# A change to a kernel

A Trainium2 kernel in raw Bass. Each change is traced through the code before it is run; then its result is given, and at the end why.

## The inputs

From the reference program:

~~~python
kernel_name = 'mk_cond_resid_d2_seqx_r4_a6ac93'
_drawn_inputs = setup_inputs
def setup_inputs(seed: int=0):
    np.random.seed(seed)
    _w = jnp.asarray
    def _rec_inputs():
        import jax
        import jax.numpy as jnp
        _rk = jax.random.key(seed)
        x = -0.000125 + 0.9999 * jax.random.normal(jax.random.fold_in(_rk, 1), (2, 1024, 256), jnp.float32)
        _lenS = 1024 - jax.random.randint(jax.random.fold_in(_rk, 7), (2,), 0, max(1, 1024 // 4) + 1, jnp.int32)
        _lenS2 = 1024 - jax.random.randint(jax.random.fold_in(_rk, 8), (2,), 0, max(1, 1024 // 4) + 1, jnp.int32)
        cond_1024 = 0.00513981 + 1.0024 * jax.random.normal(jax.random.fold_in(_rk, 11), (2, 256), jnp.float32)
        return (x, cond_1024)
    x, cond_1024 = _rec_inputs()
    def _L0_cond_setup():
        import jax, jax.numpy as jnp
        import numpy as np
        IN_FEATURES = 256
        OUT_FEATURES = 256
        BATCH = 32
        SEQ = 256
        EPS = 1e-08
        key = jax.random.key(seed)
        k1, k2, k3 = jax.random.split(key, 3)
        Efou = jax.random.normal(k1, (BATCH, SEQ, IN_FEATURES), dtype=jnp.float32)
        y = jax.random.normal(k2, (BATCH, IN_FEATURES), dtype=jnp.float32)
        weight = jax.random.normal(k3, (IN_FEATURES, OUT_FEATURES), dtype=jnp.float32)
        return {'Efou': Efou, 'y': y, 'weight': weight}
    _L0_cond_all = _L0_cond_setup()
    _L0_cond_in = {k: v for k, v in _L0_cond_all.items() if k in ('weight',)}
    del _L0_cond_all
    def _L1_cond_setup():
        import jax, jax.numpy as jnp
        import numpy as np
        import math
        N, T, D, H = (64, 128, 256, 256)
        key = jax.random.key(seed)
        k1, k2, k3, k4 = jax.random.split(key, 4)
        x = jax.random.normal(k1, (N, T, D), dtype=jnp.float32)
        h0 = jax.random.normal(k2, (N, H), dtype=jnp.float32)
        Wx = jax.random.normal(k3, (D, 4 * H), dtype=jnp.float32) / math.sqrt(D)
        Wh = jax.random.normal(k4, (H, 4 * H), dtype=jnp.float32) / math.sqrt(H)
        b = jnp.zeros((4 * H,), dtype=jnp.float32)
        return {'x': x, 'h0': h0, 'Wx': Wx, 'Wh': Wh, 'b': b}
    _L1_cond_all = _L1_cond_setup()
    _L1_cond_in = {k: v for k, v in _L1_cond_all.items() if k in ('Wx', 'Wh', 'b')}
    del _L1_cond_all
    return {'x': x, 'cond_1024': cond_1024, 'L0_cond_weight': _L0_cond_in['weight'], 'L1_cond_Wx': _L1_cond_in['Wx'], 'L1_cond_Wh': _L1_cond_in['Wh'], 'L1_cond_b': _L1_cond_in['b']}
def setup_inputs(seed=0):
    import zlib
    import numpy as np
    out = dict(_drawn_inputs(seed))
    spreads = {'L1_cond_b': (0.0, 0.355)}
    factors = {}
    for name, (base, spread) in spreads.items():
        noise = np.random.default_rng([zlib.crc32(name.encode()), seed]).standard_normal(out[name].shape)
        drawn = base * np.exp(spread * noise) if base else spread * noise
        out[name] = jnp.asarray(drawn.astype(out[name].dtype))
    for name, factor in factors.items():
        out[name] = (out[name] * factor).astype(out[name].dtype)
    return out
~~~

## The kernel

This version passes the check below. Parts that the changes do not touch are left out, as marked.

~~~python
from contextlib import ExitStack
import concourse.bass as bass
from concourse import mybir
F32 = mybir.dt.float32
F16 = mybir.dt.float16
BF16 = mybir.dt.bfloat16
U32 = mybir.dt.uint32
ALU = mybir.AluOpType
ACT = mybir.ActivationFunctionType
AX = mybir.AxisListType
P = 128
BANK = 512
# ... lines 13 to 18 stand in the diff
EXPONENT = 0x7F800000
GATE_I, GATE_F, GATE_O, GATE_G = range(4)
I_BANK, G_SUM, F_BANK, O_BANK, G_BANK, FO_SUM, CELL, O_REST = range(8)
BANK_OF_GATE = (I_BANK, F_BANK, O_BANK, G_BANK)
def cond_resid_lstm(nc, x, cond, w, wx, wh, bias, out):
    B, T, D = x.shape
    K = D // P
    M = wx.shape[1] // P
# ... lines 27 to 36 stand in the diff
        def sem(name):
            return ctx.enter_context(nc.semaphore(name))
        x_rows = sb("x_rows", [P, B * NT, D])
        w_sb = sb("w_sb", [P, K, D])
        wx_sb = sb("wx_sb", [P, K, G * D])
        wh_sb = sb("wh_sb", [P, K, G * D])
        small_rows = sb("small_rows", [NSMALL, P])
        ident = sb("ident", [P, P])
        ident_b = sb("ident_b", [P, P], BF16)
        ones_row = sb("ones_row", [1, P])
        small = sb("small", [P, NSMALL])
        ys = sb("ys", [P, B, K])
        ys2 = sb("ys2", [P, B, K])
        w2 = sb("w2", [P, K, D])
        wy = sb("wy", [P, B, K, D])
        var = sb("var", [P, CB])
        root = sb("root", [P, CB])
        d0 = sb("d0", [P, CB])
        d_tmp = sb("d_tmp", [P, 3, CB])
        d_sb = sb("d_sb", [P, CB])
        wmax = sb("wmax", [P, 1])
        wmax1 = sb("wmax1", [1, 2])
        scales_row = sb("scales_row", [1, 2])
        scales = sb("scales", [P, 2])
        w_scale = sb("w_scale", [P, 1])
        bias_s = sb("bias_s", [P, M])
        h0wh = sb("h0wh", [P, M, B])
        xt = sb("xt", [P, K, B, T])
        xw = sb("xw", [P, M, B, T])
        wh_s = sb("wh_s", [P, K, G * D])
        wh_p = sb("wh_p", [P, 2, K, G * D], F16)
        ring = sb("ring", [P, UNROLL, G, 3, CB], BF16)
        rest = sb("rest", [P, M * B, HALF])
        hring = sb("hring", [P, UNROLL, CB])
        sig_f = sb("sig_f", [P, CB])
        scan_in = sb("scan_in", [P, 6 * CB + 2 + 2])
        scan_a = scan_in[:, 0:3 * CB].rearrange("p (c s) -> p c s", s=3)
        scan_b = scan_in[:, 3 * CB + 2:6 * CB + 2].rearrange("p (c s) -> p c s", s=3)
        sig_ig = scan_in[:, 2:6 * CB + 2].rearrange("p (h c s) -> p h c s", h=2, s=3)[:, :, :, 0]
        scan_h = sb("scan_h", [P, CB, 3])
        h_parts = sb("h_parts", [P, 2, CB, 3], F16)
        y_tile = sb("y_tile", [P, K * B, P])
        y_rows = sb("y_rows", [P, B, D])
        psum = ctx.enter_context(nc.psum_tensor("psum", [P, 8, BANK], F32))
        banks = [psum[:, i, :] for i in range(8)]
        pre_f = banks[FO_SUM][:, 0:CB]
        pre_o = banks[FO_SUM][:, CB:CB + B]
# ... lines 84 to 89 stand in the diff
        s_zero, s_ident, s_identb, s_ones = sem("s_zero"), sem("s_ident"), sem("s_identb"), sem("s_ones")
        s_filled = sem("s_filled")
        s_act, s_dve = sem("s_act"), sem("s_dve")
        s_ys2, s_w2, s_wy = sem("s_ys2"), sem("s_w2"), sem("s_wy")
        s_wh2, s_wx2 = sem("s_wh2"), sem("s_wx2")
        s_wmax, s_scales = sem("s_wmax"), sem("s_scales")
        s_chain = sem("s_chain")
        s_bias, s_var, s_whs = sem("s_bias"), sem("s_var"), sem("s_whs")
        s_wh_hi, s_wh_lo, s_start = sem("s_wh_hi"), sem("s_wh_lo"), sem("s_start")
        s_table = sem("s_table")
        s_pool = sem("s_pool")
        ring_full, ring_used = sem("ring_full"), sem("ring_used")
        hring_saved, pool_seen = sem("hring_saved"), sem("pool_seen")
        h_hi, h_lo, h_all = sem("h_hi"), sem("h_lo"), sem("h_all")
        f_mm, g_mm = sem("f_mm"), sem("g_mm")
        o0_mm, o_mm = sem("o0_mm"), sem("o_mm")
        f_sum, o0_sum = sem("f_sum"), sem("o0_sum")
# ... lines 107 to 123 stand in the diff
        def read_out(g):
            who = groups[g][1]
            return (s_act if who == "act" else s_dve), sum(1 for _, e in groups[:g + 1] if e == who)
        def last_read(kind, n=None):
            found = {}
            for g, (what, who) in enumerate(groups):
                if what[0] == kind and (n is None or what[3] == n):
                    found[who] = read_out(g)
            return list(found.values())
        block = ctx.enter_context(nc.Block())
        @block.sync
        def _(sp):
            sp.dma_start(small_rows[0:B * K, :], cond.rearrange("b (k p) -> (b k) p", p=P)).then_inc(s_small, 16)
            sp.dma_start(small_rows[B * K:NSMALL, :], bias.rearrange("(m p) -> m p", p=P)).then_inc(s_small, 16)
            sp.dma_start(wh_sb[:, :, :], wh.rearrange("(k p) o -> p k o", p=P)).then_inc(s_wh, 16)
            tiles = BANK // P
            for n in range(NB):
                for b in range(B):
                    sp.dma_start(x_rows[:, b * NT + n * tiles:b * NT + (n + 1) * tiles, :],
                                 x[b, n * BANK:(n + 1) * BANK].rearrange("(n p) d -> p n d", p=P)).then_inc(s_x[b][n], 16)
            sp.dma_start(wx_sb[:, :, :], wx.rearrange("(k p) o -> p k o", p=P)).then_inc(s_wx, 16)
            def store(n):
                sp.dma_start(out[:, n * P:(n + 1) * P, :].rearrange("b t d -> t b d"), y_rows[:, :, :]).then_inc(s_out, 16)
            for n in range(NT - 1):
                sp.wait_ge(y_read, B * K * (n + 1))
                store(n)
            for b in range(B):
                sp.wait_ge(y_act, b + 1)
                sp.wait_ge(y_dve, b + 1)
                sp.dma_start(out[b, (NT - 1) * P:T, :], y_rows[:, b, :]).then_inc(s_out, 16)
            sp.wait_ge(s_out, 16 * (1 + NT - 1 + B))
        @block.gpsimd
        def _(pool):
# ... lines 157 to 162 left out
            nc.gpsimd.tensor_copy(ident_b[:, :], ident[:, :]).then_inc(s_identb, 1)
            xw_t = xw[:, :, :, :].rearrange("p m b t -> p (m b) t")
            xt_t = xt[:, :, :, :].rearrange("p k b t -> p (k b) t")
            def parts(half, part):
                return ring[:, half * HALF:(half + 1) * HALF, :, part, :].rearrange("p s g c -> p g c s")
            def by_gate(ap):
                return ap.rearrange("p (g c) s -> p g c s", g=G)
            def settle():
                pool.wait_ge(s_pool, 1)
                pool.sem_inc(s_pool, -1)
            def split(half, t0):
                src = by_gate(xw_t[:, :, bass.ds(t0, HALF)])
                res = by_gate(rest[:, :, :])
                nc.gpsimd.tensor_copy(parts(half, 0), src).then_inc(s_pool, 1)
                settle()
                nc.gpsimd.tensor_tensor(res, src, parts(half, 0), ALU.subtract).then_inc(s_pool, 1)
                settle()
                nc.gpsimd.tensor_copy(parts(half, 1), res).then_inc(s_pool, 1)
                settle()
                nc.gpsimd.tensor_tensor(parts(half, 2), res, parts(half, 1), ALU.subtract).then_inc(ring_full, 1)
            def save(half, t0):
                now = xt_t[:, :, bass.ds(t0, HALF)]
                nc.gpsimd.tensor_tensor(now, now, hring[:, half * HALF:(half + 1) * HALF, :].rearrange("p s c -> p c s"),
                                        ALU.add).then_inc(hring_saved, 1)
            nc.gpsimd.memset(rest[:, 0, 0:1], 0.0).then_inc(hring_saved, 2)
            pool.wait_ge(s_wx, 16)
            nc.gpsimd.tensor_scalar(wx_sb[:, :, GATE_G * D:G * D], wx_sb[:, :, GATE_G * D:G * D], 2.0, None, ALU.mult).then_inc(s_wx2, 1)
# ... lines 190 to 202 stand in the diff
                    pool.wait_ge(ring_used, 1)
                    pool.sem_inc(ring_used, -1)
                    split(half, t + UNROLL + half * HALF)
                    pool.wait_ge(h_all, t + (half + 1) * HALF)
# ... lines 207 to 221 stand in the diff
                save(half, T - UNROLL + half * HALF)
        @block.tensor
        def _(pe):
            def start_group(what):
                g = order[what]
                if g >= 8:
                    pe.wait_ge(*read_out(g - 8))
                return banks[g % 8]
            def mm(out_, lhs, rhs, first, last):
                return nc.tensor.matmul(out_, lhs, rhs, start=first, stop=last, skip_group_check=True)
            pe.wait_ge(s_ident, 1)
            pe.wait_ge(s_small, 32)
            nc.tensor.transpose(start_group(("small",))[:, 0:NSMALL], small_rows[:, :],
                                ident[0:NSMALL, 0:NSMALL]).then_inc(s_filled, 1)
            bank = start_group(("var",))
            pe.wait_ge(s_ys2, 1)
            pe.wait_ge(s_w2, 1)
            for m in range(K):
                for k in range(K):
                    last = mm(bank[:, m * B:(m + 1) * B], w2[:, k, m * P:(m + 1) * P], ys2[:, :, k], m == 0 and k == 0, k == K - 1)
            last.then_inc(s_filled, 1)
            def transpose_x(n):
                for b in range(B):
                    pe.wait_ge(s_x[b][n], 16)
                    for k in range(K):
                        bank = start_group(("xt", b, k, n))
                        for j in range(BANK // P):
# ... lines 249 to 263 stand in the diff
            h0 = small[:, 0:B * K].rearrange("p (b k) -> p b k", k=K)
            for m in range(M):
                for k in range(K):
                    last = mm(bank[:, m * B:(m + 1) * B], wh_sb[:, k, m * P:(m + 1) * P], h0[:, :, k], m == 0 and k == 0, k == K - 1)
            last.then_inc(s_filled, 1)
            bank = start_group(("wmax",))
            pe.wait_ge(s_wmax, 1)
            nc.tensor.transpose(bank[0:1, 0:P], wmax[:, :], ident[:, :]).then_inc(s_filled, 1)
            transpose_x(0)
            bank = start_group(("scales",))
            pe.wait_ge(s_scales, 2)
            pe.wait_ge(s_ones, 1)
            mm(bank[:, 0:2], ones_row[:, :], scales_row[:, :], True, True).then_inc(s_filled, 1)
# ... lines 277 to 296 stand in the diff
            pe.wait_ge(s_identb, 1)
            def apart(gate, first, last):
                return banks[BANK_OF_GATE[gate]][:, 2 * B * first:2 * B * last].rearrange("p (c q b) -> p c q b", q=2, b=B)
            def together(bank, first, last):
                return banks[bank][:, B * first:B * last].rearrange("p (c b) -> p c b", b=B)
            def in_ring(gate, u, part, first, last):
                return ring[:, u, gate, part, B * first:B * last].rearrange("p (c b) -> p c b", b=B)
            def input_apart(gate, u, first, last):
                columns = apart(gate, first, last)
                mm(columns.rearrange("p c q b -> p q c b"), ident_b[:, :],
                   ring[:, u, gate, 0:2, B * first:B * last].rearrange("p q (c b) -> p q c b", b=B), True, True)
                return mm(columns[:, :, 0, :], ident_b[:, :], in_ring(gate, u, 2, first, last), False, True)
            def input_together(gate, bank, u, first, last):
                for part in range(3):
                    mm_ = mm(together(bank, first, last), ident_b[:, :], in_ring(gate, u, part, first, last), part == 0, True)
                return mm_
            def products(gate, bank, h_part, first, last):
                for c in range(first, last):
                    m = gate * K + c
                    for k in range(K):
                        for w_part in range(2):
                            mm_ = mm(together(bank, c, c + 1)[:, 0, :], wh_p[:, w_part, k, m * P:(m + 1) * P],
                                     h_parts[:, h_part, k * B:(k + 1) * B, 2], False, True)
                return mm_
            def products_apart(gate, first, last):
                for c in range(first, last):
                    m = gate * K + c
                    for k in range(K):
                        for w_part in range(2):
                            mm_ = mm(apart(gate, c, c + 1)[:, 0, :, :], wh_p[:, w_part, k, m * P:(m + 1) * P],
                                     h_parts[:, :, k * B:(k + 1) * B, 2], False, True)
# ... lines 328 to 337 stand in the diff
                    input_apart(GATE_F, u, 0, K)
                    input_apart(GATE_G, u, 0, K)
                    input_together(GATE_I, I_BANK, u, 0, K)
                    pe.wait_ge(o_act, t + u + 1)
                    input_apart(GATE_O, u, 0, 1)
                    last = input_together(GATE_O, O_REST, u, 1, K)
                    if u % HALF == HALF - 1:
                        last.then_inc(ring_used, 1)
                    pe.wait_ge(h_hi, t + u + 1)
# ... lines 347 to 371 stand in the diff
                    last = nc.tensor.transpose(banks[B * b + k][:, 0:P], xt[:, k, b, T - P:T], ident[:, :])
                last.then_inc(y_filled, 1)
        @block.vector
        def _(dve):
            chain = [0]
            def link(ins):
                chain[0] += 1
                ins.then_inc(s_chain, 1)
                dve.wait_ge(s_chain, chain[0])
            def group(what):
                dve.wait_ge(s_filled, order[what] + 1)
                return bank_of(what)
            dve.wait_ge(*read_out(order[("small",)]))
            link(nc.vector.tensor_scalar(ys[:, :, :], small[:, 0:B * K].rearrange("p (b k) -> p b k", k=K),
                                         1.0 / float(D) ** 0.5, None, ALU.mult))
            nc.vector.tensor_tensor(ys2[:, :, :], ys[:, :, :], ys[:, :, :], ALU.mult).then_inc(s_ys2, 1)
            dve.wait_ge(s_w, 16)
            nc.vector.tensor_tensor(w2[:, :, :], w_sb[:, :, :], w_sb[:, :, :], ALU.mult).then_inc(s_w2, 1)
            dve.wait_ge(s_wh, 16)
            nc.vector.tensor_scalar(wh_sb[:, :, GATE_G * D:G * D], wh_sb[:, :, GATE_G * D:G * D], 2.0, None, ALU.mult).then_inc(s_wh2, 1)
            nc.vector.tensor_scalar(small[:, B * K + GATE_G * K:NSMALL], small[:, B * K + GATE_G * K:NSMALL],
                                    2.0, None, ALU.mult).then_inc(s_wh2, 1)
            dve.wait_ge(s_wh2, 2)
            nc.vector.tensor_reduce(wmax[:, :], wh_sb[:, :, :], AX.XY, ALU.max, apply_absolute_value=True).then_inc(s_wmax, 1)
            for b in range(B):
                for k in range(K):
                    nc.vector.tensor_scalar(wy[:, b, k, :], w_sb[:, k, :], ys[:, b, k:k + 1], None, ALU.mult).then_inc(s_wy, 1)
            bank = group(("var",))
            nc.vector.tensor_scalar(var[:, :], bank[:, 0:CB], EPS, None, ALU.add).then_inc(s_dve, 1)
            def read_x(n):
# ... lines 402 to 416 stand in the diff
            link(nc.vector.reciprocal(d0[:, :], root[:, :]))
            link(nc.vector.tensor_tensor(d_tmp[:, 0, :], d0[:, :], d0[:, :], ALU.mult))
            link(nc.vector.tensor_tensor(d_tmp[:, 1, :], d_tmp[:, 0, :], var[:, :], ALU.mult))
            link(nc.vector.tensor_scalar(d_tmp[:, 2, :], d_tmp[:, 1, :], -0.5, 1.5, ALU.mult, ALU.add))
            link(nc.vector.tensor_tensor(d_sb[:, :], d_tmp[:, 2, :], d0[:, :], ALU.mult))
            bank = group(("wmax",))
            nc.vector.tensor_reduce(wmax1[:, 0:1], bank[0:1, 0:P], AX.X, ALU.max).then_inc(s_dve, 1)
            dve.wait_ge(*read_out(order[("wmax",)]))
            link(nc.vector.tensor_scalar(wmax1[:, 0:1], wmax1[:, 0:1], 4.0, None, ALU.max))
            link(nc.vector.tensor_scalar(wmax1[:, 0:1].bitcast(U32), wmax1[:, 0:1].bitcast(U32), EXPONENT, None, ALU.bitwise_and))
            link(nc.vector.tensor_scalar(wmax1[:, 1:2].bitcast(U32), wmax1[:, 0:1].bitcast(U32), EXPONENT, None, ALU.bitwise_xor))
            nc.vector.tensor_scalar(scales_row[:, 0:1], wmax1[:, 1:2], 2.0 ** (W_TOP - 1 + H_SCALE), None, ALU.mult).then_inc(s_scales, 1)
            nc.vector.tensor_scalar(scales_row[:, 1:2], wmax1[:, 0:1], 2.0 ** -(W_TOP + H_SCALE), None, ALU.mult).then_inc(s_scales, 1)
            read_x(0)
            bank = group(("scales",))
            nc.vector.tensor_copy(scales[:, :], bank[:, 0:2]).then_inc(s_dve, 1)
            dve.wait_ge(*read_out(order[("scales",)]))
            nc.vector.tensor_scalar(w_scale[:, :], scales[:, 0:1], 2.0 ** -H_SCALE, None, ALU.mult).then_inc(s_bias, 1)
# ... lines 435 to 442 stand in the diff
            link(nc.vector.memset(scan_h[:, :, :], 0.0))
# ... lines 444 to 462 stand in the diff
            def parts_of(gate, chunks):
                return banks[BANK_OF_GATE[gate]][:, 0:2 * B * chunks].rearrange("p (c q b) -> p c b q", b=B, q=2)
            def by_chunk(ap):
                return ap.rearrange("p (c b) -> p c b", b=B)
            def flat(ap):
                return ap.rearrange("p c s -> p (c s)")
            dve.sem_inc(f_sum, 1)
            dve.sem_inc(o0_sum, 1)
            with dve.Fori(0, T // UNROLL) as i:
                t = i * UNROLL
                for u in range(UNROLL):
                    step = dve.snap(t + u + 2)
                    both = dve.snap((t + u + 1) * 2)
                    dve.wait_ge(f_mm, step)
                    nc.vector.tensor_reduce(by_chunk(pre_f), parts_of(GATE_F, K), AX.X, ALU.add).then_inc(f_sum, 1)
                    dve.wait_ge(g_mm, step)
                    nc.vector.tensor_reduce(by_chunk(pre_g), parts_of(GATE_G, K), AX.X, ALU.add).then_inc(ig_in, 1)
                    dve.wait_ge(f_act, step)
                    nc.vector.tensor_tensor(scan_b[:, :, 2], sig_f[:, :], cell[:, :, 2], ALU.mult).then_inc(cell_in, 1)
                    dve.wait_ge(o0_mm, step)
                    nc.vector.tensor_reduce(by_chunk(pre_o), parts_of(GATE_O, 1), AX.X, ALU.add).then_inc(o0_sum, 1)
                    dve.wait_ge(cell_in, both)
                    nc.vector.tensor_tensor_scan(flat(cell), flat(scan_a), flat(scan_b),
                                                 0.0, ALU.mult, ALU.add).then_inc(c_done, 1)
                    dve.wait_ge(t_done, step)
                    nc.vector.scalar_tensor_tensor(out=h_parts[:, 0, :, 2], in0=scan_h[:, :, 1], scalar=2.0 ** H_SCALE,
                                                   in1=scan_h[:, :, 2], op0=ALU.mult, op1=ALU.mult).then_inc(h_hi, 1)
                    dve.wait_ge(h_hi, step)
                    nc.vector.tensor_tensor_scan(flat(h_parts[:, 1, :, :]), flat(scan_h[:, :, :]), flat(h_parts[:, 0, :, :]),
                                                 0.0, ALU.mult, ALU.subtract).then_inc(h_lo, 1)
                    if u % HALF == 0:
                        dve.wait_ge(hring_saved, 2 * i + u // HALF + 1)
                    nc.vector.tensor_tensor(hring[:, u, :], scan_h[:, :, 1], scan_h[:, :, 2], ALU.mult).then_inc(h_all, 1)
            dve.wait_ge(s_out, 16 * NT)
            for b in range(B):
                dve.wait_ge(y_filled, b + 1)
                nc.vector.tensor_copy(y_rows[:, b, 0:P], banks[B * b][:, 0:P]).then_inc(y_dve, 1)
        @block.scalar
        def _(act):
            act.dma_start(w_sb[:, :, :], w.rearrange("(k p) o -> p k o", p=P)).then_inc(s_w, 16)
            def group(what):
                act.wait_ge(s_filled, order[what] + 1)
                return bank_of(what)
            bank = group(("small",))
            nc.scalar.copy(small[:, :], bank[:, 0:NSMALL]).then_inc(s_act, 1)
            def read_x(n):
                for b in range(B):
                    bank = group(("xt", b, 1, n))
                    nc.scalar.copy(xt[:, 1, b, n * BANK:(n + 1) * BANK], bank[:, :]).then_inc(s_act, 1)
            def load_tables():
                nc.scalar.activation(sig_f[:, 0:1], scales[:, 0:1], ACT.Sigmoid).then_inc(s_table, 1)
                nc.scalar.activation(sig_f[:, 1:2], scales[:, 0:1], ACT.Tanh).then_inc(o_act, 1)
            act.wait_ge(*read_out(order[("var",)]))
            nc.scalar.activation(root[:, :], var[:, :], ACT.Sqrt).then_inc(s_var, 1)
            for n in range(NB):
                read_x(n)
            act.wait_ge(s_wh2, 1)
# ... lines 520 to 539 stand in the diff
                    step = act.snap(t + u + 2)
                    both = act.snap((t + u + 1) * 2)
                    act.wait_ge(f_sum, step)
                    nc.scalar.activation(sig_f[:, :], pre_f, ACT.Sigmoid, scale=unscale).then_inc(f_act, 1)
                    act.wait_ge(ig_in, both)
                    nc.scalar.activation(sig_ig, pre_ig, ACT.Sigmoid, scale=unscale).then_inc(cell_in, 1)
                    act.wait_ge(o0_sum, step)
                    nc.scalar.activation(scan_h[:, 0:B, 1], pre_o, ACT.Sigmoid, scale=unscale).then_inc(o0_act, 1)
                    act.wait_ge(o_mm, step)
# ... lines 549 to 566 stand in the diff
                nc.scalar.copy(y_rows[:, b, P:D], banks[B * b + 1][:, 0:P]).then_inc(y_act, 1)
_INS = ['x', 'cond_1024', 'L0_cond_weight', 'L1_cond_Wx', 'L1_cond_Wh', 'L1_cond_b']
_OUTS = [((2, 1024, 256), 'float32')]
def kernel(**inputs):
    import numpy as _np
    import concourse.bacc as _bacc
    from concourse import mybir as _mybir
    from concourse.bass_utils import run_bass_kernel_spmd as _run
    nc = _bacc.Bacc("TRN2", target_bir_lowering=False, num_devices=1)
    arrays, args = {}, []
    for name in _INS:
        a = _np.ascontiguousarray(inputs[name])
        arrays[f"in_{name}_dram"] = a
        args.append(nc.dram_tensor(f"in_{name}_dram", a.shape, _mybir.dt.from_np(a.dtype), kind="ExternalInput").ap())
    for i, (shape, dtype) in enumerate(_OUTS):
        dt = _mybir.dt.from_np(_np.dtype(dtype))
        args.append(nc.dram_tensor(f"out_{i}_dram", shape, dt, kind="ExternalOutput").ap())
    cond_resid_lstm(nc, *args)
    r = _run(nc, [arrays], core_ids=[0])
    got = tuple(r.results[0][f"out_{i}_dram"] for i in range(len(_OUTS)))
    return got[0]
~~~

## The check

Each version is built for the chip and then run in the instruction-level simulator with its race detector on. The run must end, and the outputs must be finite and agree with the reference within bounds. A version can fail by a data race, a semaphore race, a deadlock, NaN or inf, wrong values, a read of memory that it has not written, or a refusal by the build. The simulator fills memory that was never written with NaN and refuses most reads of bytes that still belong to an earlier tile.

## Change 1, to the kernel above

~~~diff
--- before.py
+++ after.py
@@ -13,6 +13,8 @@
 UNROLL = 8
 HALF = UNROLL // 2
 EPS = 1e-8
+LEAD = 128
+SPAN = 32
 TILE_STEP = 2
 H_SCALE = 12
 W_TOP = 14
@@ -27,10 +29,16 @@
     G = M // K
     CB = K * B
     NT = T // P
-    TI = P // UNROLL
+    NI = T // UNROLL
+    SPANS = (T - LEAD) // SPAN
+    SI = K * M // UNROLL
+    TI = P // UNROLL // 2
+    T0 = NI - NT * TI
     NB = T // BANK
     NSMALL = B * K + M
-    assert D == K * P and G == 4 and T % BANK == 0 and T % UNROLL == 0
+    assert D == K * P and G == 4 and T % BANK == 0 and T % UNROLL == 0 and T == LEAD + SPANS * SPAN and B * LEAD <= BANK
+    assert K == 2 and (SI + 1) * UNROLL <= LEAD and SI * UNROLL <= SPAN and SPANS * SI < T0
+    assert all((T0 + n * TI) * UNROLL >= (n + 1) * P for n in range(NT - 1))
     with ExitStack() as ctx:
         def sb(name, shape, dt=F32):
             return ctx.enter_context(nc.sbuf_tensor(name, shape, dt))
@@ -84,6 +92,7 @@
         pre_g = banks[G_SUM][:, 0:CB]
         pre_ig = psum[:, I_BANK:G_SUM + 1, 0:CB]
         turned = banks[G_SUM][:, BANK - P:BANK]
+        span_now = banks[G_SUM][:, BANK - B * SPAN:BANK].rearrange("p (b t) -> p b t", b=B)
         cell = banks[CELL][:, 0:3 * CB].rearrange("p (c s) -> p c s", s=3)
         s_x = [[sem(f"s_x{b}_{n}") for n in range(NB)] for b in range(B)]
         s_w, s_wx, s_wh, s_small = sem("s_w"), sem("s_wx"), sem("s_wh"), sem("s_small")
@@ -107,17 +116,21 @@
         ig_in = sem("ig_in")
         f_act, o0_act, o_act = sem("f_act"), sem("o0_act"), sem("o_act")
         cell_in, c_done, t_done = sem("cell_in"), sem("c_done"), sem("t_done")
+        span_mm, span_read = sem("span_mm"), sem("span_read")
         y_whole, y_turned, y_read = sem("y_whole"), sem("y_turned"), sem("y_read")
         y_filled, y_act, y_dve, s_out = sem("y_filled"), sem("y_act"), sem("y_dve"), sem("s_out")
-        def per_bank(kind, n):
-            return [((kind, b, k, n), "act" if kind == "xt" and k else "dve") for b in range(B) for k in range(K)]
+        def per_bank(kind, b, n):
+            return [((kind, b, k, n), "act" if kind == "xt" and k else "dve") for k in range(K)]
+        places = [(b, n) for n in range(NB) for b in range(B)]
         groups = [(("small",), "act"), (("var",), "dve"), (("h0wh",), "dve"), (("wmax",), "dve")]
-        groups += per_bank("xt", 0) + [(("scales",), "dve")]
-        for n in range(1, NB):
-            groups += per_bank("xt", n)
-        for n in range(NB):
-            groups += per_bank("x1", n)
-        groups += [(("xw", b, m, n), "act" if m % 2 else "dve") for n in range(NB) for b in range(B) for m in range(M)]
+        for b, n in places:
+            groups += per_bank("xt", b, n)
+            if (b, n) == places[B - 1]:
+                groups += [(("scales",), "dve")]
+        for b, n in places[:-1]:
+            groups += per_bank("x1", b, n)
+        groups += [(("xw", m), "act" if m % 2 else "dve") for m in range(M)]
+        groups += per_bank("x1", *places[-1])
         order = {what: g for g, (what, _) in enumerate(groups)}
         def bank_of(what):
             return banks[order[what] % 8]
@@ -190,13 +203,11 @@
             pool.wait_ge(s_whs, 1)
             pool.wait_ge(s_wh_hi, 1)
             nc.gpsimd.tensor_tensor(wh_p[:, 1, :, :], wh_s[:, :, :], wh_p[:, 0, :, :], ALU.subtract).then_inc(s_wh_lo, 1)
-            for s, v in last_read("xw", 0):
+            for s, v in last_read("xw"):
                 pool.wait_ge(s, v)
             pool.wait_ge(s_start, 1)
             split(0, 0)
             split(1, HALF)
-            for s, v in last_read("xw"):
-                pool.wait_ge(s, v)
             def iteration(i):
                 t = i * UNROLL
                 for half in range(2):
@@ -207,15 +218,24 @@
                     pool.sem_inc(pool_seen, 1)
                     save(half, t + half * HALF)
             pool.sem_inc(y_turned, 1)
+            with pool.Fori(0, SPANS) as n:
+                pool.wait_ge(span_read, n * M + 1)
+                pool.sem_inc(pool_seen, 1)
+                for part in range(SI):
+                    iteration(pool.snap(n * SI + part))
+            pool.wait_ge(span_read, SPANS * M + 1)
+            pool.sem_inc(pool_seen, 1)
+            with pool.Fori(SPANS * SI, T0) as i:
+                iteration(i)
             with pool.Fori(0, NT - 1) as n:
-                with pool.Fori(0, TI) as i:
-                    iteration(pool.snap(n * TI + i))
-                pool.wait_ge(hring_saved, n * (2 * TI) + (2 * TI + 2))
+                pool.wait_ge(hring_saved, n * (2 * TI) + (2 * T0 + 2))
                 pool.sem_inc(pool_seen, 1)
                 pool.wait_ge(y_turned, n * (B * K) + 1)
                 pool.sem_inc(pool_seen, 1)
                 nc.gpsimd.tensor_copy(y_tile[:, :, :], xt_t[:, :, bass.ds(n * P, P)]).then_inc(y_whole, 1)
-            with pool.Fori((NT - 1) * TI, T // UNROLL - 1) as i:
+                with pool.Fori(0, TI) as i:
+                    iteration(pool.snap(n * TI + i + T0))
+            with pool.Fori(NI - TI, NI - 1) as i:
                 iteration(i)
             for half in range(2):
                 pool.wait_ge(h_all, T - UNROLL + (half + 1) * HALF)
@@ -249,15 +269,14 @@
                             last = nc.tensor.transpose(bank[:, j * P:(j + 1) * P],
                                                        x_rows[:, b * NT + n * (BANK // P) + j, k * P:(k + 1) * P], ident[:, :])
                         last.then_inc(s_filled, 1)
-            def project_x(n):
+            def project_x(b, n):
                 for s, v in last_read("xt", n):
                     pe.wait_ge(s, v)
-                for b in range(B):
-                    for m in range(K):
-                        bank = start_group(("x1", b, m, n))
-                        for k in range(K):
-                            last = mm(bank[:, :], wy[:, b, k, m * P:(m + 1) * P], xt[:, k, b, n * BANK:(n + 1) * BANK], k == 0, k == K - 1)
-                        last.then_inc(s_filled, 1)
+                for m in range(K):
+                    bank = start_group(("x1", b, m, n))
+                    for k in range(K):
+                        last = mm(bank[:, :], wy[:, b, k, m * P:(m + 1) * P], xt[:, k, b, n * BANK:(n + 1) * BANK], k == 0, k == K - 1)
+                    last.then_inc(s_filled, 1)
             bank = start_group(("h0wh",))
             pe.wait_ge(s_wh2, 1)
             pe.wait_ge(*read_out(order[("small",)]))
@@ -277,20 +296,20 @@
             for n in range(1, NB):
                 transpose_x(n)
             pe.wait_ge(s_wy, B * K)
-            for n in range(NB):
-                project_x(n)
+            for b, n in places[:-1]:
+                project_x(b, n)
             pe.wait_ge(s_wx, 16)
             pe.wait_ge(s_wx2, 1)
-            for n in range(NB):
-                for s, v in last_read("x1", n):
-                    pe.wait_ge(s, v)
-                for b in range(B):
-                    for m in range(M):
-                        bank = start_group(("xw", b, m, n))
-                        for k in range(K):
-                            last = mm(bank[:, :], wx_sb[:, k, m * P:(m + 1) * P], xt[:, k, b, n * BANK:(n + 1) * BANK], k == 0, k == K - 1)
-                        last.then_inc(s_filled, 1)
-            for s, v in last_read("xw"):
+            for s, v in last_read("x1", 0):
+                pe.wait_ge(s, v)
+            for m in range(M):
+                bank = start_group(("xw", m))
+                for k in range(K):
+                    last = mm(bank[:, 0:B * LEAD].rearrange("p (b t) -> p b t", b=B), wx_sb[:, k, m * P:(m + 1) * P],
+                              xt[:, k, :, 0:LEAD], k == 0, k == K - 1)
+                last.then_inc(s_filled, 1)
+            project_x(*places[-1])
+            for s, v in last_read("xw") + last_read("x1"):
                 pe.wait_ge(s, v)
             pe.wait_ge(s_wh_hi, 1)
             pe.wait_ge(s_wh_lo, 1)
@@ -328,10 +347,13 @@
                 return mm_
             for gate_mm in (f_mm, g_mm, o0_mm, o_mm):
                 pe.sem_inc(gate_mm, 1)
-            def iteration(i, n=None):
+            def iteration(i, n=None, part_of_span=None):
                 t = i * UNROLL
+                tile = n is not None and part_of_span is None
                 for u in range(UNROLL):
                     part = u - TILE_STEP
+                    if part_of_span is not None:
+                        m, k = divmod(part_of_span * UNROLL + u, K)
                     if u % HALF == 0:
                         pe.wait_ge(ring_full, 2 * i + u // HALF + 1)
                     pe.wait_ge(c_done, t + u + 1)
@@ -347,25 +369,39 @@
                     products(GATE_I, I_BANK, 0, 0, K)
                     pe.wait_ge(h_lo, t + u + 1)
                     products_apart(GATE_F, 0, K).then_inc(f_mm, 1)
-                    if n is not None and 0 < part <= B * K:
-                        pe.wait_ge(y_read, n * (B * K) + (part - B * K))
+                    if tile and 0 < part <= B * K:
+                        pe.wait_ge(y_read, n * (B * K) + part)
+                    if part_of_span is not None and k == 0:
+                        pe.wait_ge(span_read, n * M + (m + 1))
                     products_apart(GATE_G, 0, K).then_inc(g_mm, 1)
                     products(GATE_I, I_BANK, 1, 0, K).then_inc(ig_in, 1)
                     products_apart(GATE_O, 0, 1).then_inc(o0_mm, 1)
                     products(GATE_O, O_REST, 0, 1, K)
                     products(GATE_O, O_REST, 1, 1, K).then_inc(o_mm, 1)
-                    if n is not None and 0 <= part < B * K:
+                    if part_of_span is not None:
+                        pe.wait_ge(cell_in, (t + u + 1) * 2)
+                        last = mm(span_now, wx_sb[:, k, m * P:(m + 1) * P], xt[:, k, :, bass.ds(n * SPAN + LEAD, SPAN)],
+                                  k == 0, k == K - 1)
+                        if k == K - 1:
+                            last.then_inc(span_mm, 1)
+                    if tile and 0 <= part < B * K:
                         b, k = divmod(part, K)
                         if part == 0:
-                            pe.wait_ge(y_whole, n)
+                            pe.wait_ge(y_whole, n + 1)
                         pe.wait_ge(cell_in, (t + u + 1) * 2)
                         nc.tensor.transpose(turned, y_tile[:, k * B + b, :], ident[:, :]).then_inc(y_turned, 1)
-            with pe.Fori(0, TI) as i:
+            with pe.Fori(0, SPANS) as n:
+                for part in range(SI):
+                    iteration(pe.snap(n * SI + part), n, part)
+            pe.wait_ge(span_read, SPANS * M + 1)
+            with pe.Fori(SPANS * SI, T0) as i:
                 iteration(i)
-            with pe.Fori(1, NT) as n:
-                iteration(pe.snap(n * TI), n)
+            with pe.Fori(0, NT - 1) as n:
+                iteration(pe.snap(n * TI + T0), n)
                 with pe.Fori(1, TI) as i:
-                    iteration(pe.snap(n * TI + i))
+                    iteration(pe.snap(n * TI + i + T0))
+            with pe.Fori(NI - TI, NI) as i:
+                iteration(i)
             pe.wait_ge(hring_saved, 2 + T // HALF)
             for b in range(B):
                 for k in range(K):
@@ -402,15 +438,14 @@
                 for b in range(B):
                     bank = group(("xt", b, 0, n))
                     nc.vector.tensor_copy(xt[:, 0, b, n * BANK:(n + 1) * BANK], bank[:, :]).then_inc(s_dve, 1)
-            def add_projection(n):
+            def add_projection(b, n):
                 for s, v in last_read("xt", n):
                     dve.wait_ge(s, v)
-                for b in range(B):
-                    dve.wait_ge(s_filled, order[("x1", b, K - 1, n)] + 1)
-                    for m in range(K):
-                        now = xt[:, m, b, n * BANK:(n + 1) * BANK]
-                        nc.vector.scalar_tensor_tensor(out=now, in0=bank_of(("x1", b, m, n))[:, :], scalar=d_sb[:, m * B + b:m * B + b + 1],
-                                                       in1=now, op0=ALU.mult, op1=ALU.add).then_inc(s_dve, 1)
+                dve.wait_ge(s_filled, order[("x1", b, K - 1, n)] + 1)
+                for m in range(K):
+                    now = xt[:, m, b, n * BANK:(n + 1) * BANK]
+                    nc.vector.scalar_tensor_tensor(out=now, in0=bank_of(("x1", b, m, n))[:, :], scalar=d_sb[:, m * B + b:m * B + b + 1],
+                                                   in1=now, op0=ALU.mult, op1=ALU.add).then_inc(s_dve, 1)
             bank = group(("h0wh",))
             nc.vector.tensor_copy(h0wh[:, :, :], bank[:, 0:M * B].rearrange("p (m b) -> p m b", b=B)).then_inc(s_dve, 1)
             dve.wait_ge(s_var, 1)
@@ -435,8 +470,17 @@
             nc.vector.tensor_scalar(bias_s[:, :], small[:, B * K:NSMALL], scales[:, 0:1], None, ALU.mult).then_inc(s_bias, 1)
             for n in range(1, NB):
                 read_x(n)
-            for n in range(NB):
-                add_projection(n)
+            for b, n in places[:-1]:
+                add_projection(b, n)
+            dve.wait_ge(s_bias, 2)
+            for m in range(0, M, 2):
+                bank = group(("xw", m))
+                nc.vector.tensor_scalar(xw[:, m, :, 0:LEAD], bank[:, 0:B * LEAD].rearrange("p (b t) -> p b t", b=B),
+                                        scales[:, 0:1], bias_s[:, m:m + 1], ALU.mult, ALU.add).then_inc(s_dve, 1)
+            for s, v in last_read("xw"):
+                dve.wait_ge(s, v)
+            nc.vector.scalar_tensor_tensor(out=xw[:, :, :, 0], in0=h0wh[:, :, :], scalar=scales[:, 0:1],
+                                           in1=xw[:, :, :, 0], op0=ALU.mult, op1=ALU.add).then_inc(s_start, 1)
             link(nc.vector.memset(scan_in[:, :], 0.0))
             nc.vector.memset(scan_a[:, :, 1], 2.0)
             nc.vector.memset(scan_b[:, :, 1], -1.0)
@@ -444,19 +488,8 @@
             link(nc.vector.memset(h_parts[:, :, :, :], 0.0))
             nc.vector.memset(h_parts[:, 0, :, 0], -2.0 ** H_SCALE).then_inc(h_hi, 1)
             dve.wait_ge(h_hi, 1)
-            dve.wait_ge(s_bias, 2)
-            for n in range(NB):
-                for b in range(B):
-                    for m in range(0, M, 2):
-                        bank = group(("xw", b, m, n))
-                        nc.vector.tensor_scalar(xw[:, m, b, n * BANK:(n + 1) * BANK], bank[:, :], scales[:, 0:1],
-                                                bias_s[:, m:m + 1], ALU.mult, ALU.add).then_inc(s_dve, 1)
-                if n == 0:
-                    for s, v in last_read("xw", 0):
-                        dve.wait_ge(s, v)
-                    nc.vector.scalar_tensor_tensor(out=xw[:, :, :, 0], in0=h0wh[:, :, :], scalar=scales[:, 0:1],
-                                                   in1=xw[:, :, :, 0], op0=ALU.mult, op1=ALU.add).then_inc(s_start, 1)
-            for s, v in last_read("xw"):
+            add_projection(*places[-1])
+            for s, v in last_read("x1"):
                 dve.wait_ge(s, v)
             nc.vector.memset(pre_f, 0.0).then_inc(h_lo, 1)
             nc.vector.memset(cell, 0.0).then_inc(c_done, 1)
@@ -520,20 +553,18 @@
             act.wait_ge(s_bias, 2)
             nc.scalar.activation(wh_p[:, 0, :, :], wh_sb[:, :, :], ACT.Copy, scale=w_scale[:, :]).then_inc(s_wh_hi, 1)
             nc.scalar.activation(wh_s[:, :, :], wh_sb[:, :, :], ACT.Copy, scale=w_scale[:, :]).then_inc(s_whs, 1)
-            for n in range(NB):
-                for b in range(B):
-                    for m in range(1, M, 2):
-                        bank = group(("xw", b, m, n))
-                        nc.scalar.activation(xw[:, m, b, n * BANK:(n + 1) * BANK], bank[:, :], ACT.Identity,
-                                             bias=bias_s[:, m:m + 1], scale=scales[:, 0:1]).then_inc(s_act, 1)
-                        if n == NB - 1 and b == B - 1 and m == 1:
-                            load_tables()
+            for m in range(1, M, 2):
+                bank = group(("xw", m))
+                nc.scalar.activation(xw[:, m, :, 0:LEAD], bank[:, 0:B * LEAD].rearrange("p (b t) -> p b t", b=B), ACT.Identity,
+                                     bias=bias_s[:, m:m + 1], scale=scales[:, 0:1]).then_inc(s_act, 1)
+            load_tables()
             unscale = act.alloc_register("unscale")
             act.reg_load(unscale, scales[0:1, 1:2].bitcast(U32))
             act.sem_inc(f_act, 1)
             act.sem_inc(t_done, 1)
             act.sem_inc(s_out, 16)
-            def iteration(i, n=None):
+            act.sem_inc(span_read, 1)
+            def iteration(i, n=None, part_of_span=None):
                 t = i * UNROLL
                 for u in range(UNROLL):
                     part = u - TILE_STEP
@@ -549,18 +580,28 @@
                     nc.scalar.activation(scan_h[:, B:CB, 1], banks[O_REST][:, B:CB], ACT.Sigmoid, scale=unscale).then_inc(o_act, 1)
                     act.wait_ge(c_done, step)
                     nc.scalar.activation(scan_h[:, :, 2], cell[:, :, 2], ACT.Tanh).then_inc(t_done, 1)
-                    if n is not None and 0 <= part < B * K:
+                    if part_of_span is not None and u % K == K - 1:
+                        m = (part_of_span * UNROLL + u) // K
+                        act.wait_ge(span_mm, n * M + (m + 1))
+                        nc.scalar.activation(xw[:, m, :, bass.ds(n * SPAN + LEAD, SPAN)], span_now, ACT.Identity,
+                                             bias=bias_s[:, m:m + 1], scale=scales[:, 0:1]).then_inc(span_read, 1)
+                    if n is not None and part_of_span is None and 0 <= part < B * K:
                         b, k = divmod(part, K)
                         if part == 0:
-                            act.wait_ge(s_out, n * 16)
-                        act.wait_ge(y_turned, n * (B * K) + (part + 2 - B * K))
+                            act.wait_ge(s_out, (n + 1) * 16)
+                        act.wait_ge(y_turned, n * (B * K) + (part + 2))
                         nc.scalar.copy(y_rows[:, b, k * P:(k + 1) * P], turned).then_inc(y_read, 1)
-            with act.Fori(0, TI) as i:
+            with act.Fori(0, SPANS) as n:
+                for part in range(SI):
+                    iteration(act.snap(n * SI + part), n, part)
+            with act.Fori(SPANS * SI, T0) as i:
                 iteration(i)
-            with act.Fori(1, NT) as n:
-                iteration(act.snap(n * TI), n)
+            with act.Fori(0, NT - 1) as n:
+                iteration(act.snap(n * TI + T0), n)
                 with act.Fori(1, TI) as i:
-                    iteration(act.snap(n * TI + i))
+                    iteration(act.snap(n * TI + i + T0))
+            with act.Fori(NI - TI, NI) as i:
+                iteration(i)
             act.wait_ge(s_out, 16 * NT)
             for b in range(B):
                 act.wait_ge(y_filled, b + 1)
~~~

### Trace

1. Hunks in order. Constants: B=2, T=1024, K=2, M=8, CB=4, NT=8, NB=2.
- New `LEAD=128`, `SPAN=32`.
- NI=128, SPANS=28, SI=2, TI=8, T0=64; new asserts.
- `span_now`: G_SUM (bank 1), columns 448:512, inside `turned` (384:512).
- Semaphores `span_mm`, `span_read`; `groups` reordered, 8 `xw` groups, last `x1` pair after them.
- Pool: `last_read("xw")` before the splits; span loop waiting on `span_read`; tile loop moved to T0, copy first.
- PE: `project_x(b, n)`; lead `xw` matmuls over t<128; one span matmul per step; tile waits renumbered.
- DVE: lead read-out and `s_start` moved earlier; `add_projection(*places[-1])` last.
- ACT: lead read-out, `load_tables()` after it, `span_read` seeded 1, span read-out, renumbered tile waits.

2. Asserts. 128+28·32=1024; B·LEAD=256≤512; 24≤128; 16≤32; 56<64. (64+8n)·8=512+64n ≥ 128(n+1) for n≤6: 896≥896 at n=6. All hold.

3. Group order. g0–3 small, var, h0wh, wmax; g4–7 xt n=0; g8 scales; g9–12 xt n=1; g13–18 x1 (0,0),(1,0),(0,1); g19–26 xw; g27–28 x1 (1,1). PE fills in this order. DVE reads g13–18, even m (g19,21,23,25), then g27,28; ACT reads g20,22,24,26. Each engine's increments follow list order, so `read_out` counts hold. g27 uses bank 3, and `start_group` waits on the read of g19 first. Lead matmuls read `xt[..., 0:128]` after `last_read("x1", 0)` = g16. Span matmuls read all t≥128 after `last_read("x1")` = g28.

4. Removed waits before the DVE memsets. DVE's `memset(pre_f)` (bank 5) and `memset(cell)` (bank 6) used to follow `last_read("xw")`. Last users: bank 5 g21, bank 6 g22 (ACT). DVE now waits `last_read("xw")`, both engines, before the `s_start` instruction, and g28 after. PE enters the loop after g25, g26 and g28 are read. The moved `s_start` instruction reads `xw[..., 0]` behind that same wait.

5. `load_tables()` increments `o_act`, which PE waits on as `t+u+1`; it stays one increment, now after g26. Its `sig_f` writes precede the first f sigmoid, through `o_act`, `f_mm` and `f_sum`.

6. `span_read` counting. Seed 1, plus 1 per read-out; n·8+1 means spans 0..n−1 are all written to `xw`. Span n runs iterations 2n, 2n+1; `divmod(part·8+u, 2)` gives m=0..7, k alternating. PE at k=0 waits `n*M+(m+1)` = seed plus every earlier read-out: n=0,m=0 needs 1; n=13,m=3 needs 108; n=27,m=7 needs 224. ACT waits `span_mm` ≥ n·8+m+1, one increment per group, at odd u. Final value 225 = `SPANS*M+1`, matching the PE and pool waits.

7. Is `xw` written before `split` reads it? Pool span n splits t+8+half·4 up to 16n+23, after spans 0..n−1 cover t<128+32n. n=0: 23<128; n=27: 455<992. Iterations 56 onward follow the wait for 225, with all 1024 written. The concurrent ACT write starts at 128+32n, above 16n+23, so the bytes are disjoint.

8. Does `save` overwrite `xt` before the span matmul reads it? Span n reads 128+32n..159+32n. Pool span n saves up to 16n+15 and has waited for spans below n to be read out; spans ≥n lie at 128+32n and above. From iteration 56 (t=448) the wait for 225 covers all reads. Does `save` race with `add_projection` g27–28? Those bytes are t≥512, and `save` follows `h_all`, which DVE raises after its own wait on g28.

9. Bank 1 shared by `pre_g` and `span_now`. The Trainium skill, PSUM — Partial Sum Buffer, states that two engines on one bank and quadrant collide even at disjoint columns. Accesses per step s: DVE writes `pre_g`, ACT reads `pre_ig`, PE writes the span, ACT reads it.
- PE span write at s waits `cell_in` ≥ 2(s+1). The two increments per step are DVE's `scan_b` product and ACT's ig sigmoid; neither for s+1 can come before `f_mm` of s+1, later on PE. So the ACT read of `pre_ig`, and the DVE write it waited for through `ig_in`, are complete.
- DVE `pre_g` write at s+1 waits `g_mm`, on a later matmul; the same page states that matmuls complete in program order, so the span write is done.
- ACT span read after odd s against DVE `pre_g` write at s+1: s+1 has k=0, and `pe.wait_ge(span_read, ...)` stands before the matmuls that raise `g_mm`. At u=7 of part 1 the next trip needs (n+1)·8+1; after n=27 the wait for 225 does it.
- PE k=0 write at s+1 follows that same wait.

10. Accumulation across two steps. The k=0 matmul has start=True and clears bank 1's bits; between it and k=1 only the DVE writes `pre_g` to bank 1, as gate matmuls go to banks 0,2,3,4,7. VectorE writes leave the written-bits alone, so k=1 adds. Output is 64 fp32 columns, contiguous; the rhs is a [128,2,32] fp32 SBUF pattern with a register offset along the partition row; the ACT read is PSUM to SBUF with [128,1] scale and bias. These operands fit their engines.

11. Deadlock check in the span loop. ACT waits `span_mm` after tanh of step s; PE's span matmul needs only `cell_in` of s and `span_read` of an earlier step. PE step s+1 needs ACT's read, which needs nothing of s+1. Pool at span n needs iteration 2n−1 finished; its `ring_full` counts came from pool iteration 2n−2, in span n−1. No cycle forms.

12. Tile loop. `hring_saved` starts at 2; after j pool iterations it is 2+2j. Tile n waits 16n+130 = 2+2(64+8n), so t<512+64n is saved: n=0 needs 128, n=6 needs 896 and has 896. `y_turned` ≥ 4n+1 covers the previous tile's four transposes before `y_tile` is rewritten. PE waits `y_whole` n+1 at u=2 of iteration 64+8n; pool copies after saving iteration 63+8n, which needs nothing later. `y_read` ≥ 4n+part for part 1..4 stands before `g_mm`. ACT waits `y_turned` 4n+part+2 (seed 1) and `s_out` 16(n+1) (seed 16 plus n stores). SP's `4(n+1)` matches 7 tiles. `turned` first overwrites the span columns at iteration 64, after the wait for 225.

13. Loop coverage. PE and ACT: 0–55, 56–63, 64–119, 120–127. Pool: the same up to 126, then the two tail saves; total 2+256 = `2 + T // HALF`. The last split reads up to 126·8+15=1023.

14. Semaphore races. `span_read` and `span_mm` each have one incrementing engine and exact counts, and each next increment depends on the other side's wait; pool's waits are cumulative and followed by `pool_seen`. The ACT seed is issued before any read-out.

15. Weighing. No fault is certain on the printed lines. The riskiest new access is ACT's read of `span_now` in bank 1 against the next step's DVE write of `pre_g`, closed by `pe.wait_ge(span_read, n * M + (m + 1))` ahead of `g_mm`. Remaining doubt lies in register use of the added loops, which the printed lines do not settle. The forecast is a pass.

Verdict before the run: it passes the check (chance of passing: 80 in 100).

### Result

The version passed the check.

## Why change 1 passed

A near version failed with a data race:

~~~text
PsumBankConflict: PSUM bank conflict (core 0): DVE WRITE(psum) and the earlier Activation READ(psum) both use PSUM bank 1, partitions 0-31, and nothing orders them: the earlier instruction is Activation instruction #2479 and engine DVE is only synchronized with Activation instructions through #2478.
Prior Instruction I-4474 : ACT Activation out=[dt.float32@xw_set:R[Activation_tmp_4472][[16384, 128], [1024, 2], [1, 32]]] in=[dt.float32@psum_set+960:[[4096, 128], [1, 64]], dt.float32@bias_s_set+7:[[8, 128], [1, 1]], dt.float32@scales_set:[[2, 128], [1, 1]], 0] func=ActivationFunctionType.Identity  update:S[span_read]++1
[cut]
~~~

From that version to this one:

~~~diff
--- before.py
+++ after.py
@@ -394,4 +394,5 @@
                 for part in range(SI):
                     iteration(pe.snap(n * SI + part), n, part)
+            pe.wait_ge(span_read, SPANS * M + 1)
             with pe.Fori(SPANS * SI, T0) as i:
                 iteration(i)
~~~

The change puts `span_now` in G_SUM (bank 1, columns 448:512), the bank where DVE writes `pre_g` every step. The Trainium skill, PSUM — Partial Sum Buffer, states that two engines on one bank and quadrant collide even at disjoint columns; the message applies the same rule.

DVE does not wait on `span_read`. The order runs through PE: its `span_read` wait precedes `products_apart(GATE_G, 0, K).then_inc(g_mm, 1)`, and DVE waits on `g_mm` before writing `pre_g`. Inside the span loop, `pe.wait_ge(span_read, n * M + (m + 1))` supplies this at each k=0 step, up to 224 at n=27, m=7. The last read-out raises the count to 225 and has no span step after it. `pe.wait_ge(span_read, SPANS * M + 1)` covers it before iteration 56.

The near version lacks that line. Its message shows ACT reading `psum_set+960` (512+448, `span_now`) with `bias_s_set+7` (m=7), which points to the last read-out, since earlier m=7 reads keep the in-loop wait. The DVE instruction is cut from the message; it is likely the `tensor_reduce` into `pre_g` at t=448. DVE is synchronized only through #2478, likely the tanh that raises `t_done` just ahead of the read-out #2479. A chip run: not run.

The trace in hindsight. Step 9 decided it: it listed the four accesses to bank 1, paired ACT's `span_now` read with DVE's next `pre_g` write, and noted "after n=27 the wait for 225 does it", the line the near version lacks. Step 15 ranked that pair as riskiest but quoted only the in-loop wait. The build settles step 15's doubt on register use in the added loops.

To carry over. When a loop orders one trip's PSUM read against another engine's write to the same bank by a wait in the next trip, check the final trip separately: the loop that follows must order its first write to that bank after the last read too, as the wait for the last count before the instruction that releases the writer does here.
